# A change to a kernel

A Trainium2 kernel in Tile for eight cores. Each change is traced through the code before it is run; then its result is given, and at the end why.

## The inputs

From the reference program:

~~~python
kernel_name = 'mk_flamingo_gated_d2_seqx_r8_3b3645'
~~~

The reference program's inputs, by name, type and shape, before any split over the cores:

~~~text
x: bfloat16 [16, 100, 128]
ctx_1024: bfloat16 [16, 1444, 128]
g_xattn: bfloat16 [2]
g_ffn: bfloat16 [2]
L0_xattn_ln_m_w: bfloat16 [128]
L0_xattn_ln_m_b: bfloat16 [128]
L0_xattn_ln_l_w: bfloat16 [128]
L0_xattn_ln_l_b: bfloat16 [128]
L0_xattn_Wq: bfloat16 [128, 512]
L0_xattn_Wkv: bfloat16 [128, 1024]
L0_xattn_Wout: bfloat16 [512, 128]
L0_ffn_weight: bfloat16 [128, 128]
L0_ffn_aux_weight1: bfloat16 [128, 128]
L0_ffn_aux_weight2: bfloat16 [128, 128]
L0_ffn_bias: bfloat16 [128]
L1_xattn_Wq: bfloat16 [1024, 128]
L1_xattn_Wk: bfloat16 [1024, 128]
L1_xattn_Wv: bfloat16 [1024, 128]
L1_xattn_Wo: bfloat16 [128, 1024]
L1_xattn_bo: bfloat16 [128]
L1_ffn_W_in: bfloat16 [128, 128]
L1_ffn_in_norm_w: bfloat16 [128]
L1_ffn_Wr: bfloat16 [8, 128]
L1_ffn_expert_bias: bfloat16 [8]
L1_ffn_Wg: bfloat16 [8, 512, 128]
L1_ffn_Wu: bfloat16 [8, 512, 128]
L1_ffn_Wd: bfloat16 [8, 128, 512]
L1_ffn_enorm_w: bfloat16 [8, 128]
L1_ffn_out_norm_w: bfloat16 [128]
L1_ffn_W_out: bfloat16 [128, 128]
~~~

## The kernel

This version passes the check below.

~~~python
from contextlib import ExitStack
from concourse import mybir
F32 = mybir.dt.float32
BF = mybir.dt.bfloat16
AF = mybir.ActivationFunctionType
ALU = mybir.AluOpType
AX = mybir.AxisListType
NB = 2
NT = 100
D = 128
NK = 1444
MAIN = 1408
TAIL = NK - MAIN
NE = 8
FF = 512
EPS = 1e-5
REPS = 1.1920928955078125e-07
R128 = 128 ** 0.5
CORES = ("core_a", "core_b", "hbm")
def input_shard_spec():
    return {"x": (CORES, None, None), "ctx_1024": (CORES, None, None)}
def kernel(tc, ins, outs):
    nc = tc.nc
    with (
        tc.sbuf_pool(name="const", bufs=1) as cp,
        tc.sbuf_pool(name="work", bufs=2) as wk,
        tc.sbuf_pool(name="probs", bufs=6) as pp,
        tc.psum_pool(name="ps_m", bufs=2) as ps_m,
        nc.allow_low_precision(reason="bf16 matmul operands"),
    ):
        Kernel(tc, ins, outs[0], cp, wk, pp, ps_m).run()
class Fillers:
    def __init__(self):
        self.q = []
    def add(self, *gens):
        self.q.extend(gens)
    def advance(self, n):
        while n > 0 and self.q:
            try:
                next(self.q[0])
                n -= 1
            except StopIteration:
                self.q.pop(0)
    def drain(self):
        self.advance(10**9)
def mix(*gens):
    gens = list(gens)
    while gens:
        for g in list(gens):
            try:
                next(g)
                yield
            except StopIteration:
                gens.remove(g)
class Kernel:
    def __init__(self, tc, ins, out, cp, wk, pp, ps_m):
        self.tc, self.nc, self.ins, self.out = tc, tc.nc, ins, out
        self.cp, self.wk, self.pp = cp, wk, pp
        self.ps_m = ps_m
        self.fill = Fillers()
        self.safe = False
        self.qw1, self.x2T = {}, {}
    def m(self, shape, name, dtype=F32):
        return self.ps_m.tile(shape, dtype, tag="m", name=name)
    def s2(self, name):
        return self.ps_s.tile([128, 2, 512], F32, tag="s", name=name)
    def raw_col(self, name, eng):
        raw = self.cp.tile([128, 1], BF, name=name + "_raw")
        eng.dma_start(out=raw[:], in_=self.ins[name].rearrange("(d o) -> d o", o=1))
        return raw
    def row(self, name, n, eng):
        t = self.cp.tile([128, n], BF, name=name + "_r")
        src = self.ins[name]
        src = src[:, :].flatten() if len(src.shape) > 1 else src[:]
        eng.dma_start(out=t[:], in_=src.partition_broadcast(128))
        return t
    def cvt(self, r, name):
        t = self.cp.tile([128, 1], F32, name=name)
        self.nc.gpsimd.tensor_copy(out=t[:], in_=r[:])
        return t
    def load_ctx(self, b, eng, a, c):
        ctx = self.ins["ctx_1024"]
        if a < 11:
            eng.dma_start(
                out=self.ctx[b][:, a:c, :], in_=ctx[b, 0:MAIN, :].rearrange("(p j) d -> p j d", j=11)[:, a:c, :]
            )
        else:
            eng.dma_start(out=self.ctx[b][0:TAIL, 11, :], in_=ctx[b, MAIN:NK, :])
    def load_w1(self, n, eng):
        t = self.cp.tile([128, 8, D], BF, name="w1" + n)
        eng.dma_start(out=t[:], in_=self.ins["L1_xattn_" + n].rearrange("(k p) d -> p k d", p=128))
        self.w1[n] = t
    def startup(self):
        from concourse.masks import make_identity
        nc, cp, ins = self.nc, self.cp, self.ins
        sp, act, dve = nc.sync, nc.scalar, nc.vector
        names = {"wl": "L0_xattn_ln_l_w", "bl": "L0_xattn_ln_l_b", "wm": "L0_xattn_ln_m_w", "bm": "L0_xattn_ln_m_b"}
        self.idf = cp.tile([128, 128], F32, name="idf")
        make_identity(nc, self.idf[:])
        self.mhalf = cp.tile([128, 16], F32, name="mhalf")
        dve.memset(self.mhalf[:], -0.5)
        self.ctx = [cp.tile([128, 12, D], BF, name=f"ctx{b}") for b in range(NB)]
        self.ctxT = [cp.tile([128, 12, D], BF, name=f"ctxT{b}") for b in range(NB)]
        for b in range(NB):
            dve.memset(self.ctx[b][:, 11, :], 0.0)
        self.qTm = cp.tile([128, NB, 2, 4, NT], BF, name="qTm")
        for i in range(2):
            nc.gpsimd.memset(self.qTm[64 - 64 * i : 128 - 64 * i, :, i, :, :], 0.0)
        self.x100 = cp.tile([NT, NB, D], BF, name="x100")
        sp.dma_start(out=self.x100[:], in_=ins["x"].rearrange("b t d -> t b d"))
        self.load_ctx(0, act, 0, 4)
        raw = {"wm": self.raw_col(names["wm"], act)}
        self.wkv0 = cp.tile([128, 1024], BF, name="wkv0")
        sp.dma_start(out=self.wkv0[:], in_=ins["L0_xattn_Wkv"][:, :])
        self.wq0 = cp.tile([128, 512], BF, name="wq0")
        sp.dma_start(out=self.wq0[:], in_=ins["L0_xattn_Wq"][:, :])
        raw["wl"] = self.raw_col(names["wl"], sp)
        raw["bl"] = self.raw_col(names["bl"], sp)
        self.load_ctx(0, sp, 4, 11)
        self.load_ctx(0, sp, 11, 12)
        self.wm_r = self.row(names["wm"], D, sp)
        self.bm_r = self.row(names["bm"], D, sp)
        raw["bm"] = self.raw_col(names["bm"], sp)
        self.load_ctx(1, sp, 0, 11)
        self.load_ctx(1, sp, 11, 12)
        self.wl_r = self.row(names["wl"], D, sp)
        self.bl_r = self.row(names["bl"], D, sp)
        self.gx = self.row("g_xattn", 2, sp)
        self.gf = self.row("g_ffn", 2, sp)
        self.w1 = {}
        warm = cp.tile([128, 1], F32, name="warm")
        act.activation(out=warm[:], in_=self.mhalf[:, 0:1], func=AF.Exp)
        self.mvl = cp.tile([NT, NB, 2], F32, name="mv_lat")
        self.r2 = cp.tile([NT, NB], F32, name="r2")
        self.z = cp.tile([NT, NB, D], BF, name="zlat")
        self.lq = cp.tile([128, NB, NT], BF, name="lq")
        self.lk = cp.tile([128, NB, NT], BF, name="lk")
        self.kT = cp.tile([128, NB, 4, NT], BF, name="kT")
        self.qw = cp.tile([128, NB, 8, NT], BF, name="qw")
        self.lat = cp.tile([NT, NB, D], BF, name="lat")
        self.last_qw = {}
        self.idb = cp.tile([128, 128], BF, name="idb")
        self.ctx_alloc(0)
        self.ctx_alloc(1)
        st = cp.tile([NT, 6], F32, name="st_x0")
        dve.bn_stats(out=st[:], in_=self.x100[:, 0, :])
        dve.tensor_copy(out=self.idb[:], in_=self.idf[:])
        dve.bn_aggr(out=self.mvl[:, 0, :], in_=st[:])
        self.bn(0, 0)
        self.rsqrt(self.r2[:, 0:1], self.mvl[:, 0, 1:2], EPS * EPS, scale=1.0 + EPS)
        self.ctx_transpose(0, 0, act.copy)
        self.bn(0, 1)
        self.bn(0, 2)
        self.wm_c, self.wl_c, self.bl_c = (self.cvt(raw[k], k + "_c") for k in ("wm", "wl", "bl"))
        self.lat_z(0)
        wc = cp.tile([128, 128], BF, name="wc")
        dve.tensor_scalar(out=wc[:], in0=self.idf[:], scalar1=-1.0 / 128, scalar2=self.wm_c[:], op0=ALU.add, op1=ALU.mult)
        self.cw = cp.tile([128, 128], BF, name="cw")
        q = self.lat_q(0)
        next(q)
        self.bn(0, 3)
        pow0 = self.aggr(0, 0)
        self.wkT = cp.tile([128, 4, D], BF, name="wkT")
        t = self.m([128, 4, D], "wkT_ps")
        for k in range(4):
            nc.tensor.matmul(t[:, k, :], lhsT=self.wkv0[:, k * 128 : (k + 1) * 128], rhs=wc[:], start=True, stop=True)
        act.copy(out=self.wkT[:], in_=t[:])
        next(q)
        self.ctx_transpose(0, 4, act.copy)
        dve.scalar_tensor_tensor(out=self.cw[:], in0=self.idf[:], scalar=-1.0 / 128, in1=self.wm_r[:], op0=ALU.add, op1=ALU.mult)
        for j in range(4, 6):
            self.bn(0, j)
        for _ in q:
            pass
        self.qw_mm = self.last_mm
        self.bm_c = self.cvt(raw["bm"], "bm_c")
        self.bd = cp.tile([128, 1], F32, name="bd")
        nc.gpsimd.tensor_tensor(out=self.bd[:], in0=self.bl_c[:], in1=self.bm_c[:], op=ALU.subtract)
        self.bm_raw = raw["bm"]
        self.ctx_values(0, 0)
        for j in range(6, 8):
            self.bn(0, j)
        pow4 = self.aggr(0, 4)
        self.ctx_transpose(0, 8, act.copy)
        self.gates = [i.ins for i in (pow4, self.qw_mm, self.last_qw[0], self.last_qw[1])]
    def late_loads(self):
        nc, cp, ins = self.nc, self.cp, self.ins
        sp = nc.sync
        self.load_w1("Wq", sp)
        self.load_w1("Wk", sp)
        self.wout0 = cp.tile([128, 4, D], BF, name="wout0")
        sp.dma_start(out=self.wout0[:], in_=ins["L0_xattn_Wout"].rearrange("(k p) d -> p k d", p=128))
        self.f0 = []
        for i, n in enumerate(("L0_ffn_weight", "L0_ffn_aux_weight1", "L0_ffn_aux_weight2")):
            t = cp.tile([128, D], BF, name=f"f0_{i}")
            sp.dma_start(out=t[:], in_=ins[n][:, :])
            self.f0.append(t)
        self.fb0 = cp.tile([128, D], BF, name="fb0")
        nc.gpsimd.memset(self.fb0[:], 0.0)
        sp.dma_start(out=self.fb0[0:1, :], in_=ins["L0_ffn_bias"].rearrange("(o d) -> o d", o=1))
        bo_raw = self.raw_col("L1_xattn_bo", sp)
        self.load_w1("Wv", sp)
        self.woT1 = cp.tile([128, 8, D], BF, name="woT1")
        sp.dma_start_transpose(out=self.woT1[:], in_=ins["L1_xattn_Wo"][:, :])
        inw_raw = self.raw_col("L1_ffn_in_norm_w", sp)
        onw_raw = self.raw_col("L1_ffn_out_norm_w", sp)
        self.win = cp.tile([128, D], BF, name="win")
        sp.dma_start(out=self.win[:], in_=ins["L1_ffn_W_in"][:, :])
        self.wr = cp.tile([128, D], BF, name="wr")
        nc.gpsimd.memset(self.wr[:], 0.0)
        sp.dma_start(out=self.wr[0:NE, :], in_=ins["L1_ffn_Wr"][:, :])
        self.eb_r = self.row("L1_ffn_expert_bias", NE, sp)
        self.enw_r = self.row("L1_ffn_enorm_w", NE * D, sp)
        self.woutT = cp.tile([128, 1, D], BF, name="woutT")
        sp.dma_start_transpose(out=self.woutT[:], in_=ins["L1_ffn_W_out"][:, :])
        self.wgT = cp.tile([128, 1, NE * FF], BF, name="wgT")
        sp.dma_start_transpose(out=self.wgT[:], in_=ins["L1_ffn_Wg"].rearrange("e f d -> (e f) d"))
        self.wuT = cp.tile([128, 1, NE * FF], BF, name="wuT")
        sp.dma_start_transpose(out=self.wuT[:], in_=ins["L1_ffn_Wu"].rearrange("e f d -> (e f) d"))
        self.wdT = cp.tile([128, 4, NE * D], BF, name="wdT")
        sp.dma_start_transpose(out=self.wdT[:], in_=ins["L1_ffn_Wd"].rearrange("e d f -> (e d) f"))
        self.late_raw = dict(bo=bo_raw, inw=inw_raw, onw=onw_raw)
    def late_consts(self):
        nc, cp = self.nc, self.cp
        self.bd_r = cp.tile([128, D], F32, name="bd_r")
        nc.gpsimd.tensor_tensor(out=self.bd_r[:], in0=self.bl_r[:], in1=self.bm_r[:], op=ALU.subtract)
        self.bmb = cp.tile([128, NT], BF, name="bmb")
        nc.gpsimd.tensor_copy(out=self.bmb[:], in_=self.bm_raw[:].to_broadcast([128, NT]))
        self.ones = cp.tile([128, 128], BF, name="ones")
        nc.gpsimd.memset(self.ones[:], 1.0)
        self.sel = cp.tile([128, 256], BF, name="sel")
        nc.gpsimd.memset(self.sel[:], 0.0)
        nc.gpsimd.memset(self.sel[:, 127:128], 1.0)
        self.erow = cp.tile([128, 16, 128], BF, name="erow")
        nc.gpsimd.tensor_copy(out=self.erow[:], in_=self.idf[:, 0:16].unsqueeze(2).to_broadcast([128, 16, 128]))
        self.rd = [cp.tile([128, w], BF, name=f"rd{i}") for i, w in enumerate((NT, NT, 50, 50, 50, 50))]
        self.nrd = 0
        self.okc = cp.tile([128, 6], F32, name="okc")
        for t in self.rd:
            nc.gpsimd.memset(t[:], 1.0)
        self.cenf = cp.tile([128, D], F32, name="cenf")
        nc.gpsimd.tensor_scalar(out=self.cenf[:], in0=self.idf[:], scalar1=-1.0 / 128, scalar2=None, op0=ALU.add)
        self.tgx = cp.tile([128, 2], F32, name="tgx")
        nc.scalar.activation(out=self.tgx[:], in_=self.gx[:], func=AF.Tanh)
        self.tgf = cp.tile([128, 2], F32, name="tgf")
        nc.scalar.activation(out=self.tgf[:], in_=self.gf[:], func=AF.Tanh)
    def moe_bufs(self):
        cp = self.cp
        self.oT1, self.x3T, self.hTb, self.hTf, self.actb, self.ow = ([] for _ in range(6))
        for b in range(NB):
            for lst, name, shape, dt in (
                (self.oT1, "oT1", [128, 16, NT], BF), (self.x3T, "x3T", [128, NT], F32),
                (self.hTb, "hTb", [128, NT], BF), (self.hTf, "hTf", [128, NT], F32),
                (self.actb, "actb", [128, NE, 4, NT], BF), (self.ow, "ow", [128, NT], BF),
            ):
                lst.append(cp.tile(shape, dt, name=f"{name}_{b}"))
    def rsqrt(self, dst, src, eps, scale=None):
        nc = self.nc
        p, n = src.shape[0], src.shape[1]
        if scale is None:
            nc.vector.tensor_scalar(out=dst, in0=src, scalar1=eps, scalar2=None, op0=ALU.add)
        else:
            nc.vector.tensor_scalar(out=dst, in0=src, scalar1=scale, scalar2=eps, op0=ALU.mult, op1=ALU.add)
        return self.pow(dst)
    def pow(self, t):
        p, n = t.shape[0], t.shape[1]
        return self.nc.gpsimd.tensor_tensor(out=t, in0=t, in1=self.mhalf[0:p, 0:n], op=ALU.pow)
    def rpow(self, dst, src, eps):
        self.nc.gpsimd.tensor_scalar(out=dst, in0=src, scalar1=eps, scalar2=None, op0=ALU.add)
        return self.pow(dst)
    def stats(self, x, mv, tag):
        nc, wk = self.nc, self.wk
        st = wk.tile([128, 6], F32, name="st_" + tag, tag="st")
        p = x.shape[0]
        nc.vector.bn_stats(out=st[0:p, :], in_=x)
        nc.vector.bn_aggr(out=mv, in_=st[0:p, :])
    def norm_T(self, x, name):
        nc, wk = self.nc, self.wk
        mv = wk.tile([NT, 2], F32, name="mv_" + name, tag="mv")
        rs = wk.tile([NT, 1], F32, name="rs_" + name, tag="rs")
        self.stats(x, mv[:], name)
        self.rsqrt(rs[:], mv[:, 1:2], EPS)
        yield
        xn = wk.tile([NT, D], BF, name="xn", tag="xn")
        nc.vector.tensor_scalar(out=xn[:], in0=x, scalar1=mv[:, 0:1], scalar2=rs[:], op0=ALU.subtract, op1=ALU.mult)
        yield
        t = self.m([128, NT], "xT_ps", BF)
        nc.tensor.transpose(t[:], xn[:], self.idb[0:NT, 0:NT])
        xT = wk.tile([128, NT], BF, name="xT", tag="xT")
        nc.vector.tensor_copy(out=xT[:], in_=t[:])
        yield
        self.nT = xT
    def lat_stats(self, b):
        self.stats(self.x100[:, b, :], self.mvl[:, b, :], f"lat{b}")
        self.rsqrt(self.r2[:, b : b + 1], self.mvl[:, b, 1:2], EPS * EPS, scale=1.0 + EPS)
    def lat_z(self, b):
        self.nc.vector.tensor_scalar(
            out=self.z[:, b, :], in0=self.x100[:, b, :], scalar1=self.mvl[:, b, 0:1], scalar2=self.r2[:, b : b + 1],
            op0=ALU.subtract, op1=ALU.mult,
        )
    def lat_q(self, b):
        nc = self.nc
        zT = self.m([128, NT], "zT", BF)
        nc.tensor.transpose(zT[:], self.z[:, b, :], self.idb[0:NT, 0:NT])
        self.zT = zT
        nc.vector.tensor_scalar(
            out=self.lq[:, b, :], in0=zT[:], scalar1=self.wl_c[:], scalar2=self.bl_c[:], op0=ALU.mult, op1=ALU.add
        )
        yield
        t = self.m([128, 4, NT], "qT_ps")
        for k in range(4):
            nc.tensor.matmul(t[:, k, :], lhsT=self.wq0[:, k * 128 : (k + 1) * 128], rhs=self.lq[:, b, :], start=True, stop=True)
        nc.scalar.mul(out=self.qTm[0:64, b, 0, :, :], in_=t[0:64, :, :], mul=0.125)
        nc.vector.tensor_scalar(out=self.qTm[64:128, b, 1, :, :], in0=t[64:128, :, :], scalar1=0.125, scalar2=None, op0=ALU.mult)
        yield
        for i in range(2):
            t = self.m([128, 4, NT], "qw_ps")
            for k in range(4):
                mm = nc.tensor.matmul(t[:, k, :], lhsT=self.wkT[:, k, :], rhs=self.qTm[:, b, i, k, :], start=True, stop=True)
            eng = (nc.scalar.copy, nc.vector.tensor_copy)[i]
            self.last_mm = mm
            self.last_qw[i] = eng(out=self.qw[:, b, 4 * i : 4 * i + 4, :], in_=t[:])
            yield
    def lat_kv(self, b):
        nc = self.nc
        zT = self.m([128, NT], "zT", BF)
        nc.tensor.transpose(zT[:], self.z[:, b, :], self.idb[0:NT, 0:NT])
        nc.vector.tensor_scalar(
            out=self.lk[:, b, :], in0=zT[:], scalar1=self.wl_c[:], scalar2=self.bd[:], op0=ALU.mult, op1=ALU.add
        )
        yield
        t = self.m([128, 4, NT], "kT_ps")
        for k in range(4):
            nc.tensor.matmul(t[:, k, :], lhsT=self.wkv0[:, k * 128 : (k + 1) * 128], rhs=self.lk[:, b, :], start=True, stop=True)
        nc.vector.tensor_copy(out=self.kT[:, b, :, :], in_=t[:])
        yield
        nc.gpsimd.tensor_tensor(out=self.lat[:, b, :], in0=self.z[:, b, :], in1=self.wl_r[0:NT, :], op=ALU.mult)
        nc.gpsimd.tensor_tensor(out=self.lat[:, b, :], in0=self.lat[:, b, :], in1=self.bd_r[0:NT, :], op=ALU.add)
        yield
    def lat_b1(self):
        self.lat_stats(1)
        yield
        self.lat_z(1)
        yield
        yield from self.lat_q(1)
        yield from self.lat_kv(1)
    def ctx_transpose(self, b, j0, evac):
        nc = self.nc
        t = self.m([128, 4, 128], "cT_ps", BF)
        for j in range(j0, j0 + 4):
            nc.tensor.transpose(t[:, j - j0, :], self.ctx[b][:, j, :], self.idb[:])
        evac(out=self.ctxT[b][:, j0 : j0 + 4, :], in_=t[:])
    def ctx_alloc(self, b):
        cp = self.cp
        if b == 0:
            self.rstd, self.vz, self.cmv, self.cst = {}, {}, {}, {}
        self.cst[b] = cp.tile([128, 12, 6], F32, name=f"cst{b}")
        self.cmv[b] = cp.tile([128, 12, 2], F32, name=f"cmv{b}")
        self.rstd[b] = cp.tile([128, 12], F32, name=f"crs{b}")
        self.vz[b] = cp.tile([128, 12, D], BF, name=f"vz{b}")
    def bn(self, b, j):
        self.nc.vector.bn_stats(out=self.cst[b][:, j, :], in_=self.ctx[b][:, j, :])
    def aggr(self, b, j0):
        for j in range(j0, j0 + 4):
            self.nc.vector.bn_aggr(out=self.cmv[b][:, j, :], in_=self.cst[b][:, j, :])
        return self.rsqrt(self.rstd[b][:, j0 : j0 + 4], self.cmv[b][:, j0 : j0 + 4, 1], EPS)
    def ctx_stats(self, b, j0):
        for j in range(j0, j0 + 4):
            self.bn(b, j)
        self.aggr(b, j0)
    def ctx_values(self, b, j0):
        nc = self.nc
        t = self.m([128, 4, D], "v_ps")
        for j in range(j0, j0 + 4):
            nc.tensor.matmul(t[:, j - j0, :], lhsT=self.ctxT[b][:, j, :], rhs=self.cw[:], start=True, stop=True)
        nc.vector.tensor_tensor(
            out=self.vz[b][:, j0 : j0 + 4, :], in0=t[:], in1=self.rstd[b][:, j0 : j0 + 4].unsqueeze(2).to_broadcast([128, 4, D]),
            op=ALU.mult,
        )
    def ctx_gen(self, b, groups, transpose=True):
        nc = self.nc
        for j0 in groups:
            if transpose:
                self.ctx_transpose(b, j0, nc.scalar.copy)
            self.ctx_stats(b, j0)
            yield
            self.ctx_values(b, j0)
            yield
    def ctx_values_gen(self, b, j0):
        self.ctx_values(b, j0)
        yield
    def prep_w0(self):
        nc, cp = self.nc, self.cp
        wvT = cp.tile([128, 4, D], BF, name="wvT")
        t = self.m([128, 4, D], "wvT_ps", BF)
        for k in range(4):
            nc.tensor.transpose(t[:, k, :], self.wkv0[:, 512 + k * 128 : 512 + (k + 1) * 128], self.idb[:])
        nc.scalar.copy(out=wvT[:], in_=t[:])
        yield
        self.n0 = cp.tile([128, 8, D], BF, name="n0")
        for i in range(2):
            t = self.m([128, 4, D], "n0_ps")
            for k in range(4):
                sl = slice(64 * i, 64 * i + 64)
                nc.tensor.matmul(t[:, k, :], lhsT=wvT[sl, k, :], rhs=self.wout0[sl, k, :], start=True, stop=True)
            nc.scalar.copy(out=self.n0[:, 4 * i : 4 * i + 4, :], in_=t[:])
            yield
        t = self.m([128, D], "n0s_ps")
        for k in range(4):
            nc.tensor.matmul(t[:], lhsT=wvT[:, k, :], rhs=self.wout0[:, k, :], start=(k == 0), stop=(k == 3))
        self.n0s = cp.tile([128, D], BF, name="n0s")
        nc.vector.tensor_copy(out=self.n0s[:], in_=t[:])
        wT = cp.tile([128, 2, D], BF, name="ffT")
        t = self.m([128, 2, D], "ffT_ps", BF)
        nc.tensor.transpose(t[:, 0, :], self.f0[0][:], self.idb[:])
        nc.tensor.transpose(t[:, 1, :], self.f0[1][:], self.idb[:])
        nc.vector.tensor_copy(out=wT[:], in_=t[:])
        yield
        t = self.m([128, D], "a12_ps")
        nc.tensor.matmul(t[:], lhsT=wT[:, 1, :], rhs=self.f0[2][:], start=True, stop=True)
        a12 = cp.tile([128, D], BF, name="a12")
        nc.vector.tensor_copy(out=a12[:], in_=t[:])
        yield
        t = self.m([128, D], "wc0_ps")
        nc.tensor.matmul(t[:], lhsT=wT[:, 0, :], rhs=a12[:], start=True, stop=True)
        self.wc0 = cp.tile([128, D], BF, name="wc0")
        nc.vector.tensor_copy(out=self.wc0[:], in_=t[:])
        yield
    def heads1(self, dst, wa, wb, name):
        nc = self.nc
        for i in range(2):
            sl = slice(64 * i, 64 * i + 64)
            for k0 in (0, 4):
                t = self.m([128, 4, D], name)
                for k in range(k0, k0 + 4):
                    nc.tensor.matmul(t[:, k - k0, :], lhsT=wa[sl, k, :], rhs=wb[sl, k, :], start=True, stop=True)
                o = dst[:, i * 8 + k0 : i * 8 + k0 + 4, :]
                eng = nc.vector.tensor_copy if k0 and name == "n1_ps" else nc.scalar.copy
                eng(out=o, in_=t[:])
                yield
    def prep_m1(self):
        self.m1 = self.cp.tile([128, 16, D], BF, name="m1")
        yield from self.heads1(self.m1, self.w1["Wq"], self.w1["Wk"], "m1_ps")
        nc, cp = self.nc, self.cp
        self.bo_c = cp.tile([128, 1], F32, name="bo_c")
        nc.vector.tensor_scalar(out=self.bo_c[:], in0=self.late_raw["bo"][:], scalar1=self.tgx[:, 1:2], scalar2=None, op0=ALU.mult)
        yield
    def prep_n1(self):
        nc, cp = self.nc, self.cp
        self.n1 = cp.tile([128, 16, D], BF, name="n1")
        yield from self.heads1(self.n1, self.w1["Wv"], self.woT1, "n1_ps")
        t = self.m([128, D], "winT_ps", BF)
        nc.tensor.transpose(t[:], self.win[:], self.idb[:])
        wiT = cp.tile([128, D], F32, name="wiT")
        nc.vector.tensor_copy(out=wiT[:], in_=t[:])
        yield
        t = self.m([128, D], "cwin_ps")
        nc.tensor.matmul(t[:], lhsT=self.cenf[:], rhs=wiT[:], start=True, stop=True)
        self.cwin = cp.tile([128, D], F32, name="cwin")
        nc.vector.tensor_copy(out=self.cwin[:], in_=t[:])
        yield
        t = self.m([128, 128], "wrT_ps", BF)
        nc.tensor.transpose(t[:], self.wr[:], self.idb[:])
        self.wrT = cp.tile([128, NE], F32, name="wrT")
        nc.vector.tensor_copy(out=self.wrT[:], in_=t[:, 0:NE])
        self.inw_c = self.cvt(self.late_raw["inw"], "inw_c")
        ws = cp.tile([128, 1], F32, name="onw_s")
        nc.vector.scalar_tensor_tensor(
            out=ws[:], in0=self.late_raw["onw"][:], scalar=R128, in1=self.tgf[:, 1:2], op0=ALU.mult, op1=ALU.mult
        )
        self.woutS = cp.tile([128, D], BF, name="woutS")
        nc.vector.tensor_scalar(out=self.woutS[:], in0=self.woutT[:, 0, :], scalar1=ws[:], scalar2=None, op0=ALU.mult)
        yield
    def attend(self, steps, H, nq, oT, short=False):
        nc, wk, pp = self.nc, self.wk, self.pp
        hc = H // 2
        n = hc * nq
        ops = [self.ps_o.tile([128, n], F32, tag="o", name="o") for c in range(2)]
        accs = [
            wk.tile([128, 2, n], BF, name="accv", tag="accv"),
            wk.tile([128, 2, n], BF, name="accg", tag="accg"),
        ]
        last = len(steps) - 1
        pool_steps = {1, 4, 7} if H == 16 else {2, 5, 8}
        groups = [[i for i in range(len(steps)) if i not in pool_steps], sorted(pool_steps)]
        P = {}
        def add(i):
            g = int(i in pool_steps)
            lst, acc, eng = groups[g], accs[g], (nc.vector, nc.gpsimd)[g]
            k = lst.index(i)
            r = steps[i]["rows"]
            if k == 1:
                eng.tensor_tensor(out=acc[:], in0=P[lst[0]][:], in1=P[i][:], op=ALU.add)
            elif k > 1:
                eng.tensor_tensor(out=acc[0:r], in0=acc[0:r], in1=P[i][0:r], op=ALU.add)
        def pv(i):
            st = steps[i]
            kr = st["v"].shape[0]
            for c in range(2):
                nc.tensor.matmul(ops[c][:], lhsT=st["v"], rhs=P[i][0:kr, c, :], start=(i == 0), stop=(i == last))
            if not (short and i >= last - 1):
                add(i)
        if self.safe:
            bmx = self.row_max(steps, n)
        for i, st in enumerate(steps):
            P[i] = pp.tile([128, 2, n], BF, name="P", tag="P")
            s = self.s2("s")
            m = st["out"]
            for c in range(2):
                st["score"](s[0:m, c, 0:n], c)
            if self.safe:
                r = st["rows"]
                if r < m:
                    nc.vector.memset(P[i][:], 0.0)
                d = self.gp.tile([128, 2, n], F32, name="dif", tag="dif")
                nc.vector.scalar_tensor_tensor(
                    out=d[0:r], in0=s[0:r, :, 0:n], scalar=self.scale_of(st, r), in1=bmx[0:r], op0=ALU.mult, op1=ALU.subtract
                )
                nc.scalar.activation(out=P[i][0:r, :, :], in_=d[0:r], func=AF.Exp)
            else:
                kw = {} if st["scale"] is None else {"scale": st["scale"]}
                nc.scalar.activation(out=P[i][0:m, :, :], in_=s[0:m, :, 0:n], func=AF.Exp, **kw)
            if i > 0:
                pv(i - 1)
            yield
        pv(last)
        if not short:
            nc.vector.tensor_tensor(out=accs[0][:], in0=accs[0][:], in1=accs[1][:], op=ALU.add)
        parts = [(accs[0], 128)]
        if short:
            parts = [(accs[1], 128), (accs[0], 128), (P[last - 1], 128), (P[last], steps[last]["rows"])]
        osb = wk.tile([128, 2, n], BF, name="osb", tag="osb")
        nc.scalar.copy(out=osb[:, 0, :], in_=ops[0][:])
        nc.vector.tensor_copy(out=osb[:, 1, :], in_=ops[1][:])
        def finish():
            dps = self.m([128, nq], "den")
            for i, (acc, r) in enumerate(parts):
                acc = acc[:].rearrange("p c n -> p (c n)")
                for h in range(H):
                    nc.tensor.matmul(
                        dps[:], lhsT=self.sel[0:r, 127 - h : 255 - h], rhs=acc[0:r, h * nq : (h + 1) * nq],
                        start=(i == 0 and h == 0), stop=(i == len(parts) - 1 and h == H - 1),
                    )
            slot = self.nrd
            rd = self.rd[slot]
            self.nrd += 1
            nc.vector.reciprocal(out=rd[0:H, 0:nq], in_=dps[0:H, :])
            yield
            for c in range(2):
                r = self.m([128, n], "rbc")
                for h in range(hc):
                    nc.tensor.matmul(
                        r[:, h * nq : (h + 1) * nq], lhsT=self.erow[:, c * hc + h, :], rhs=rd[:, 0:nq], start=True, stop=True
                    )
                nc.vector.tensor_tensor(
                    out=oT[:, c * hc : (c + 1) * hc, :], in0=osb[:, c, :].rearrange("p (h q) -> p h q", h=hc),
                    in1=r[:].rearrange("p (h q) -> p h q", h=hc), op=ALU.mult,
                )
                yield
            if not self.safe and slot < 5:
                self.check(slot)
                yield
        self.fill.q.insert(0, finish())
    def scale_of(self, st, r):
        sc = st["scale"]
        return 1.0 if sc is None else sc if isinstance(sc, float) else sc[0:r]
    def row_max(self, steps, n):
        from concourse import bass_isa
        nc, gp = self.nc, self.gp
        mx = gp.tile([128, 2, n], F32, name="mx", tag="mx")
        nc.vector.memset(mx[:], -3.0e38)
        for st in steps:
            s = self.s2("s")
            m, r = st["out"], st["rows"]
            for c in range(2):
                st["score"](s[0:m, c, 0:n], c)
            nc.vector.scalar_tensor_tensor(
                out=mx[0:r], in0=s[0:r, :, 0:n], scalar=self.scale_of(st, r), in1=mx[0:r], op0=ALU.mult, op1=ALU.max
            )
        bmx = gp.tile([128, 2, n], F32, name="bmx", tag="bmx")
        nc.gpsimd.partition_all_reduce(bmx[:], mx[:], channels=128, reduce_op=bass_isa.ReduceOp.max)
        return bmx
    def attn0(self, b):
        nc = self.nc
        steps = []
        for j in range(12):
            def score(s, c, j=j):
                nc.tensor.matmul(s, lhsT=self.ctxT[b][:, j, :], rhs=self.qw[:, b, 4 * c : 4 * c + 4, :], start=True, stop=True)
            steps.append(dict(rows=128 if j < 11 else TAIL, out=128, score=score,
                              scale=self.rstd[b][:, j : j + 1], v=self.vz[b][:, j, :]))
        def score_lat(s, c):
            for k in range(4):
                nc.tensor.matmul(
                    s[:, k * NT : (k + 1) * NT], lhsT=self.kT[:, b, k, :],
                    rhs=self.qTm[:, b, c, k, :], start=True, stop=True,
                )
        steps.insert(11, dict(rows=NT, out=NT, score=score_lat, scale=None, v=self.lat[:, b, :]))
        self.oT0 = self.wk.tile([128, 8, NT], BF, name="oT0", tag="oT0")
        return self.attend(steps, 8, NT, self.oT0)
    def attn1(self, b, q0, q1, short=False):
        nc = self.nc
        steps = []
        for j in range(12):
            def score(s, c, j=j):
                nc.tensor.matmul(s, lhsT=self.ctxT[b][:, j, :], rhs=self.qw1[b][:, 8 * c : 8 * c + 8, q0:q1], start=True, stop=True)
            steps.append(dict(rows=128 if j < 11 else TAIL, out=128, score=score, scale=0.125, v=self.ctx[b][:, j, :]))
        return self.attend(steps, 16, q1 - q0, self.oT1[b][:, :, q0:q1], short)
    def post0(self, b, oT):
        nc, wk, cp = self.nc, self.wk, self.cp
        y = self.m([NT, D], "y0")
        for h in range(8):
            nc.tensor.matmul(y[:], lhsT=oT[:, h, :], rhs=self.n0[:, h, :], start=(h == 0), stop=False)
        nc.tensor.matmul(y[:], lhsT=self.bmb[:], rhs=self.n0s[:], start=False, stop=True)
        x1 = wk.tile([NT, D], F32, name="x1", tag="x1")
        nc.vector.scalar_tensor_tensor(
            out=x1[:], in0=y[:], scalar=self.tgx[0:NT, 0:1], in1=self.x100[:, b, :], op0=ALU.mult, op1=ALU.add
        )
        yield
        yield from self.norm_T(x1[:], f"f{b}")
        h = self.m([NT, D], "h0")
        nc.tensor.matmul(h[:], lhsT=self.nT[:], rhs=self.wc0[:], start=True, stop=False)
        nc.tensor.matmul(h[:], lhsT=self.ones[:, 0:NT], rhs=self.fb0[:], start=False, stop=True)
        th = wk.tile([NT, D], F32, name="th", tag="th")
        nc.scalar.activation(out=th[:], in_=h[:], func=AF.Tanh)
        yield
        x2 = wk.tile([NT, D], F32, name="x2", tag="x2")
        nc.vector.scalar_tensor_tensor(out=x2[:], in0=th[:], scalar=self.tgf[0:NT, 0:1], in1=x1[:], op0=ALU.mult, op1=ALU.add)
        yield
        yield from self.norm_T(x2[:], f"q{b}")
        if not self.safe:
            self.qw1[b] = cp.tile([128, 16, NT], BF, name=f"qw1_{b}")
            self.x2T[b] = cp.tile([128, NT], F32, name=f"x2T_{b}")
        qw = self.qw1[b]
        qT = self.nT
        for h0 in range(0, 16, 4):
            t = self.m([128, 4, NT], "qw1_ps")
            for k in range(4):
                nc.tensor.matmul(t[:, k, :], lhsT=self.m1[:, h0 + k, :], rhs=qT[:], start=True, stop=True)
            nc.vector.tensor_copy(out=qw[:, h0 : h0 + 4, :], in_=t[:])
            yield
        t = self.m([128, NT], "x2T_ps")
        nc.tensor.transpose(t[:], x2[:], self.idf[0:NT, 0:NT])
        x2T = self.x2T[b]
        nc.vector.tensor_scalar(out=x2T[:], in0=t[:], scalar1=self.bo_c[:], scalar2=None, op0=ALU.add)
        yield
    def chain(self, b):
        nc, wk = self.nc, self.wk
        n, q = NT, slice(0, NT)
        oT, x3T, hTb, hTf = (l[b] for l in (self.oT1, self.x3T, self.hTb, self.hTf))
        yT = self.m([128, n], "yT")
        for h in range(16):
            nc.tensor.matmul(yT[:], lhsT=self.n1[:, h, :], rhs=oT[:, h, q], start=(h == 0), stop=(h == 15))
        nc.vector.scalar_tensor_tensor(
            out=x3T[:, q], in0=yT[:], scalar=self.tgx[:, 1:2], in1=self.x2T[b][:, q], op0=ALU.mult, op1=ALU.add
        )
        yield
        u = self.m([NT, D], "u")
        nc.tensor.matmul(u[:], lhsT=x3T[:], rhs=self.cwin[:], start=True, stop=True)
        xt = self.m([NT, D], "x3n")
        nc.tensor.transpose(xt[:], x3T[:], self.idf[:])
        ss = wk.tile([NT, 1], F32, name="ss", tag="ss")
        junk = wk.tile([NT, D], BF, name="junk", tag="junk")
        nc.scalar.activation(out=junk[:], in_=u[:], func=AF.Square, accum_out=ss[:])
        mv = wk.tile([NT, 2], F32, name="mv3", tag="mv")
        self.stats(xt[:], mv[:], "m")
        x3 = wk.tile([NT, D], F32, name="x3", tag="x3")
        nc.vector.tensor_copy(out=x3[:], in_=xt[:])
        rs = wk.tile([NT, 1], F32, name="rsh", tag="rsh")
        nc.vector.tensor_scalar(out=rs[:], in0=mv[:, 1:2], scalar1=REPS, scalar2=REPS * EPS, op0=ALU.mult, op1=ALU.add)
        nc.vector.scalar_tensor_tensor(out=rs[:], in0=ss[:], scalar=1.0 / 128, in1=rs[:], op0=ALU.mult, op1=ALU.add)
        self.pow(rs[:])
        yield
        usb = wk.tile([NT, D], F32, name="usb", tag="usb")
        nc.vector.tensor_scalar(out=usb[:], in0=u[:], scalar1=rs[:], scalar2=None, op0=ALU.mult)
        yield
        hT = self.m([128, n], "hT_ps")
        nc.tensor.transpose(hT[:], usb[:], self.idf[0:NT, 0:NT])
        nc.vector.tensor_scalar(out=hTb[:, q], in0=hT[:], scalar1=self.inw_c[:], scalar2=None, op0=ALU.mult)
        nc.scalar.mul(out=hTf[:, q], in_=hT[:], mul=self.inw_c[:])
        yield
        gate = wk.tile([NT, NE], F32, name="gate", tag="gate")
        lg = self.m([NT, NE], "lg")
        nc.tensor.matmul(lg[:], lhsT=hTf[:], rhs=self.wrT[:], start=True, stop=True)
        lb = wk.tile([NT, NE], F32, name="lb", tag="lb")
        nc.vector.tensor_tensor(out=lb[:], in0=lg[:], in1=self.eb_r[0:NT, :], op=ALU.add)
        top = wk.tile([NT, NE], F32, name="top", tag="top")
        nc.vector.max(out=top[:], in_=lb[:])
        mk = wk.tile([NT, NE], F32, name="mk", tag="mk")
        nc.vector.tensor_scalar(out=mk[:], in0=lb[:], scalar1=top[:, 1:2], scalar2=R128, op0=ALU.is_ge, op1=ALU.mult)
        ml = wk.tile([NT, NE], F32, name="ml", tag="ml")
        sm = wk.tile([NT, 1], F32, name="sm", tag="sm")
        nc.vector.scalar_tensor_tensor(out=ml[:], in0=lg[:], scalar=-0.5 / R128, in1=mk[:], op0=ALU.mult, op1=ALU.mult)
        nc.vector.tensor_reduce(out=sm[:], in_=ml[:], axis=AX.X, op=ALU.add)
        tg = wk.tile([NT, NE], F32, name="tg", tag="tg")
        nc.scalar.activation(out=tg[:], in_=lg[:], func=AF.Tanh, bias=sm[:])
        nc.vector.scalar_tensor_tensor(out=gate[:], in0=tg[:], scalar=1.0, in1=mk[:], op0=ALU.add, op1=ALU.mult)
        self.moe_in[b] = (gate, x3)
        yield
    def moe(self, b, check_at=-1):
        nc, wk = self.nc, self.wk
        n, q = NT, slice(0, NT)
        hTb, actb = (l[b] for l in (self.hTb, self.actb))
        gate, _ = self.moe_in[b]
        oss = wk.tile([NT, NE], F32, name="oss", tag="oss")
        co = wk.tile([NT, NE], F32, name="co", tag="co")
        rw = wk.tile([NT, NE, D], BF, name="rw", tag="rw")
        dg = wk.tile([NT, NE, NT], BF, name="dg", tag="dg")
        def gu(e):
            g, u = (self.ps_g.tile([128, 4, n], F32, tag="g", name=f"gu{i}") for i in range(2))
            for t, w in ((g, self.wgT), (u, self.wuT)):
                for k in range(4):
                    o = e * FF + k * 128
                    self.last_mm = nc.tensor.matmul(t[:, k, :], lhsT=w[:, 0, o : o + 128], rhs=hTb[:], start=True, stop=True)
            a = wk.tile([128, 4, n], F32, name="am", tag="am", bufs=3)
            nc.scalar.activation(out=a[:], in_=g[:], func=AF.Silu)
            self.last_mult = nc.vector.tensor_tensor(out=actb[:, e, :, :], in0=a[:], in1=u[:], op=ALU.mult).ins
        oe = {}
        def down(e):
            oe[e] = t = self.ps_e.tile([NT, D], F32, tag="e", name="oe")
            for k in range(4):
                self.last_mm = nc.tensor.matmul(t[:], lhsT=actb[:, e, k, :], rhs=self.wdT[:, k, e * D : (e + 1) * D], start=(k == 0), stop=(k == 3))
            j2 = wk.tile([NT, D], BF, name="junk2", tag="junk2")
            nc.scalar.activation(out=j2[:], in_=t[:], func=AF.Square, accum_out=oss[:, e : e + 1])
            nc.vector.tensor_tensor(out=rw[:, e, :], in0=t[:], in1=self.enw_r[0:NT, e * D : (e + 1) * D], op=ALU.mult)
        def coef(a, c):
            self.rpow(co[:, a:c], oss[:, a:c], 128 * REPS)
            nc.gpsimd.tensor_tensor(out=co[:, a:c], in0=co[:, a:c], in1=gate[:, a:c], op=ALU.mult)
        def diag(a, c):
            for e in range(a, c):
                nc.vector.tensor_scalar(out=dg[:, e, :], in0=self.idb[0:NT, 0:NT], scalar1=co[:, e : e + 1], scalar2=None, op0=ALU.mult)
        gu(0)
        yield
        gu(1)
        yield
        for e in range(NE):
            down(e)
            if e + 2 < NE:
                gu(e + 2)
            if e == check_at:
                with self.tc.issue_after(self.last_mult):
                    self.check_all()
            if e == 2:
                coef(0, 3)
            if e == 4:
                diag(0, 3)
                coef(3, 5)
            if e == 6:
                diag(3, 5)
                coef(5, 7)
            yield
        coef(7, 8)
        diag(5, 8)
        yield
        self.moe_rw[b] = rw, dg
    def moe_out(self, b, after):
        nc, wk = self.nc, self.wk
        n = NT
        rw, dg = self.moe_rw[b]
        ow = self.ow[b]
        x3 = self.moe_in[b][1]
        with self.tc.issue_after(after):
            o = self.m([128, n], "moT")
            om = self.m([NT, D], "moN")
            for a, c in ((0, 5), (5, 7), (7, 8)):
                for e in range(a, c):
                    nc.tensor.matmul(o[:], lhsT=rw[:, e, :], rhs=dg[:, e, :], start=(e == 0), stop=(e == NE - 1))
                for e in range(a, c):
                    nc.tensor.matmul(om[:], lhsT=dg[:, e, :], rhs=rw[:, e, :], start=(e == 0), stop=(e == NE - 1))
        nc.vector.tensor_copy(out=ow[:], in_=o[:])
        s2 = wk.tile([NT, 1], F32, name="s2", tag="s2")
        j2 = wk.tile([NT, D], BF, name="junk2", tag="junk2")
        nc.scalar.activation(out=j2[:], in_=om[:], func=AF.Square, accum_out=s2[:])
        yield
        sh = self.m([NT, D], "shat")
        nc.tensor.matmul(sh[:], lhsT=ow[:], rhs=self.woutS[:], start=True, stop=True)
        ro = wk.tile([NT, 1], F32, name="ro", tag="ro")
        self.rpow(ro[:], s2[:], 4 * 128 * REPS)
        yield
        nc.vector.scalar_tensor_tensor(out=self.mine[:, b, :], in0=sh[:], scalar=ro[:], in1=x3[:], op0=ALU.mult, op1=ALU.add)
        yield
    def check(self, i):
        nc, wk = self.nc, self.wk
        t = self.rd[i]
        w = t.shape[1]
        lo = wk.tile([128, NT], F32, name="lo", tag="lo")
        nc.gpsimd.tensor_scalar(out=lo[:, 0:w], in0=t[:], scalar1=1.0e-30, scalar2=None, op0=ALU.is_ge)
        hi = wk.tile([128, NT], F32, name="hi", tag="hi")
        nc.gpsimd.tensor_scalar(out=hi[:, 0:w], in0=t[:], scalar1=1.0e25, scalar2=None, op0=ALU.is_le)
        nc.gpsimd.tensor_tensor(out=lo[:, 0:w], in0=lo[:, 0:w], in1=hi[:, 0:w], op=ALU.mult)
        nc.vector.tensor_reduce(out=self.okc[:, i : i + 1], in_=lo[:, 0:w], axis=AX.X, op=ALU.min)
    def check_all(self):
        nc, cp = self.nc, self.cp
        self.check(5)
        ok = cp.tile([128, 1], BF, name="ok")
        nc.vector.tensor_reduce(out=ok[:], in_=self.okc[:], axis=AX.X, op=ALU.min)
        t = self.m([1, 1], "okn")
        nc.tensor.matmul(t[:], lhsT=ok[:], rhs=self.ones[:, 0:1], start=True, stop=True)
        self.okn = cp.tile([1, 1], mybir.dt.int32, name="okn")
        nc.vector.tensor_copy(out=self.okn[:], in_=t[:])
    def again(self):
        self.safe = True
        self.nrd = 0
        fill = self.fill
        def go(*gens):
            for g in gens:
                for _ in g:
                    pass
                fill.drain()
        with self.tc.psum_pool(name="ps_s2", bufs=2) as self.ps_s, self.tc.psum_pool(name="ps_o2", bufs=2) as self.ps_o:
            for b in range(NB):
                go(self.attn0(b))
                go(self.post0(b, self.oT0))
            for b in range(NB):
                go(self.attn1(b, 0, 50), self.attn1(b, 50, 100))
        with self.tc.psum_pool(name="ps_g2", bufs=4) as self.ps_g, self.tc.psum_pool(name="ps_e2", bufs=2) as self.ps_e:
            for b in range(NB):
                go(self.chain(b), self.moe(b))
                go(self.moe_out(b, self.last_mm.ins))
    def stage(self, main, rate):
        owed = 0.0
        for _ in main:
            owed += rate
            k = int(owed)
            owed -= k
            self.fill.advance(k)
    def run(self):
        tc, nc, cp, fill = self.tc, self.nc, self.cp, self.fill
        self.mine = cp.tile([NT, NB, D], BF, name="mine")
        every = cp.tile([NT, 8, NB * D], BF, name="every")
        with tc.psum_pool(name="ps_s", bufs=2) as self.ps_s, tc.psum_pool(name="ps_o", bufs=2) as self.ps_o:
            ET = mybir.EngineType
            with tc.manual_schedule(engines={ET.SP, ET.PE, ET.DVE, ET.Activation, ET.Pool}):
                self.startup()
            self.late_loads()
            self.moe_bufs()
            self.moe_in, self.moe_rw = {}, {}
            with ExitStack() as es:
                for ins in self.gates:
                    es.enter_context(tc.issue_after(ins))
                self.late_consts()
                fill.add(
                    self.ctx_values_gen(0, 4), self.ctx_gen(0, (8,), False), self.lat_kv(0), self.lat_b1(),
                    self.ctx_gen(1, (0, 4, 8)), self.prep_w0(),
                )
                self.stage(self.attn0(0), 2.0)
                fill.add(mix(self.post0(0, self.oT0), self.prep_m1()))
                self.stage(self.attn0(1), 2.0)
            fill.drain()
            fill.add(mix(self.post0(1, self.oT0), self.prep_n1()))
            self.stage(self.attn1(0, 0, 50), 1.5)
            self.stage(self.attn1(0, 50, 100), 1.5)
            fill.drain()
            fill.add(self.chain(0))
            self.stage(self.attn1(1, 0, 50), 1.0)
            self.stage(self.attn1(1, 50, 100, True), 1.0)
            fill.drain()
        with tc.psum_pool(name="ps_g", bufs=4, reuse_waits="tile") as self.ps_g, tc.psum_pool(name="ps_e", bufs=2, reuse_waits="tile") as self.ps_e:
            tail = Fillers()
            tail.add(self.moe(0))
            for _ in self.chain(1):
                tail.advance(2)
            tail.drain()
            for i, _ in enumerate(self.moe(1, 5)):
                if i == 3:
                    tail.add(self.moe_out(0, self.last_mm.ins))
                if i > 3:
                    tail.advance(1)
            tail.add(self.moe_out(1, self.last_mm.ins))
            tail.drain()
        okn = nc.values_load(self.okn[0:1, 0:1], min_val=0, max_val=128)
        with tc.If(okn < 128, preferred_fallthrough_block=False):
            with tc.sbuf_pool(name="guard", bufs=1) as self.gp:
                self.again()
        mine = self.mine[:].rearrange("p g d -> p (g d)")
        with tc.collective(replica_groups=[list(range(8))], shared_outs=[every[:]], sems=1) as cc:
            (recv,) = cc.sems
            cc.remote_dma_broadcast_einops(every[:], mine, remote_sem=recv, repeat="R p f -> S p R f")
            cc.wait_inc(recv, 16, acquire=[every[:]])
        nc.sync.dma_start(
            out=self.out.rearrange("(r g) p d -> p r g d", r=8, g=NB),
            in_=every[:].rearrange("p r (g d) -> p r g d", g=NB),
        )
~~~

## The check

Each version is built for the chip and then run in the instruction-level simulator with its race detector on. The run must end, and the outputs must be finite and agree with the reference within bounds. A version can fail by a data race, a semaphore race, a deadlock, NaN or inf, wrong values, a read of memory that it has not written, or a refusal by the build. The simulator fills memory that was never written with NaN and refuses most reads of bytes that still belong to an earlier tile. Tile gives a tile its slot at its first write; tiles of one tag take their slots in the order in which the code first writes them, while other ready work may be reordered; a deadlock over slots is found when the kernel is built. The race detector takes semaphore waits and drains, with what follows from them, as order. Queue order serves between TensorE's matmuls and transposes, except in the row-tile case below; on another engine it does not order a compute instruction's write after an earlier compute instruction's read, whatever the distance. It also counts as data races, when nothing orders them, two engines on one PSUM bank and 32-partition quadrant, reads included; two matmuls from different row tiles of one tiling mode into one bank and quadrant; and two Pool instructions in which different Q7 cores both read or both write the same 16 partitions, the cores being counted from each operand's start partition. A wait on an engine's compute instruction covers its earlier compute instructions. Most reads of SBUF or PSUM bytes last written under another tensor's name are refused, padding included.

## Change 1, to the kernel above

~~~diff
--- before.py
+++ after.py
@@ -292,7 +292,7 @@
         self.nT = xT
     def lat_stats(self, b):
         self.stats(self.x100[:, b, :], self.mvl[:, b, :], f"lat{b}")
-        self.rsqrt(self.r2[:, b : b + 1], self.mvl[:, b, 1:2], EPS * EPS, scale=1.0 + EPS)
+        return self.rsqrt(self.r2[:, b : b + 1], self.mvl[:, b, 1:2], EPS * EPS, scale=1.0 + EPS)
     def lat_z(self, b):
         self.nc.vector.tensor_scalar(
             out=self.z[:, b, :], in0=self.x100[:, b, :], scalar1=self.mvl[:, b, 0:1], scalar2=self.r2[:, b : b + 1],
@@ -338,8 +338,6 @@
         nc.gpsimd.tensor_tensor(out=self.lat[:, b, :], in0=self.lat[:, b, :], in1=self.bd_r[0:NT, :], op=ALU.add)
         yield
     def lat_b1(self):
-        self.lat_stats(1)
-        yield
         self.lat_z(1)
         yield
         yield from self.lat_q(1)
@@ -367,7 +365,7 @@
     def ctx_stats(self, b, j0):
         for j in range(j0, j0 + 4):
             self.bn(b, j)
-        self.aggr(b, j0)
+        return self.aggr(b, j0)
     def ctx_values(self, b, j0):
         nc = self.nc
         t = self.m([128, 4, D], "v_ps")
@@ -489,10 +487,11 @@
             lst, acc, eng = groups[g], accs[g], (nc.vector, nc.gpsimd)[g]
             k = lst.index(i)
             r = steps[i]["rows"]
-            if k == 1:
-                eng.tensor_tensor(out=acc[:], in0=P[lst[0]][:], in1=P[i][:], op=ALU.add)
-            elif k > 1:
-                eng.tensor_tensor(out=acc[0:r], in0=acc[0:r], in1=P[i][0:r], op=ALU.add)
+            for c in (slice(0, 1), slice(1, 2)) if g else (slice(0, 2),):
+                if k == 1:
+                    eng.tensor_tensor(out=acc[:, c], in0=P[lst[0]][:, c], in1=P[i][:, c], op=ALU.add)
+                elif k > 1:
+                    eng.tensor_tensor(out=acc[0:r, c], in0=acc[0:r, c], in1=P[i][0:r, c], op=ALU.add)
         def pv(i):
             st = steps[i]
             kr = st["v"].shape[0]
@@ -580,7 +579,7 @@
         bmx = gp.tile([128, 2, n], F32, name="bmx", tag="bmx")
         nc.gpsimd.partition_all_reduce(bmx[:], mx[:], channels=128, reduce_op=bass_isa.ReduceOp.max)
         return bmx
-    def attn0(self, b):
+    def attn0(self, b, short=False):
         nc = self.nc
         steps = []
         for j in range(12):
@@ -596,7 +595,7 @@
                 )
         steps.insert(11, dict(rows=NT, out=NT, score=score_lat, scale=None, v=self.lat[:, b, :]))
         self.oT0 = self.wk.tile([128, 8, NT], BF, name="oT0", tag="oT0")
-        return self.attend(steps, 8, NT, self.oT0)
+        return self.attend(steps, 8, NT, self.oT0, short)
     def attn1(self, b, q0, q1, short=False):
         nc = self.nc
         steps = []
@@ -636,7 +635,8 @@
             t = self.m([128, 4, NT], "qw1_ps")
             for k in range(4):
                 nc.tensor.matmul(t[:, k, :], lhsT=self.m1[:, h0 + k, :], rhs=qT[:], start=True, stop=True)
-            nc.vector.tensor_copy(out=qw[:, h0 : h0 + 4, :], in_=t[:])
+            eng = nc.scalar.copy if h0 % 8 else nc.vector.tensor_copy
+            eng(out=qw[:, h0 : h0 + 4, :], in_=t[:])
             yield
         t = self.m([128, NT], "x2T_ps")
         nc.tensor.transpose(t[:], x2[:], self.idf[0:NT, 0:NT])
@@ -837,12 +837,15 @@
             with ExitStack() as es:
                 for ins in self.gates:
                     es.enter_context(tc.issue_after(ins))
+                pows = [self.ctx_stats(0, 8), self.lat_stats(1)]
+                for p in pows:
+                    es.enter_context(tc.issue_after(p.ins))
                 self.late_consts()
                 fill.add(
-                    self.ctx_values_gen(0, 4), self.ctx_gen(0, (8,), False), self.lat_kv(0), self.lat_b1(),
+                    self.ctx_values_gen(0, 4), self.ctx_values_gen(0, 8), self.lat_kv(0), self.lat_b1(),
                     self.ctx_gen(1, (0, 4, 8)), self.prep_w0(),
                 )
-                self.stage(self.attn0(0), 2.0)
+                self.stage(self.attn0(0, True), 2.0)
                 fill.add(mix(self.post0(0, self.oT0), self.prep_m1()))
                 self.stage(self.attn0(1), 2.0)
             fill.drain()
~~~

### Trace

1. The hunks, in order.
 - `lat_stats` returns the Pool `pow` on `r2[:, b:b+1]`. No buffer changes.
 - `lat_b1` loses `self.lat_stats(1)` and one yield, so it begins with `lat_z(1)`.
 - `ctx_stats` returns the `pow` of `aggr`.
 - `add` in `attend` splits each Pool add into two, over c = 0:1 and 1:2 of `acc` and `P` (tags `accg`, `P`).
 - `attn0` gains `short` and passes it to `attend`.
 - `post0` evacuates the `qw1_ps` chunks at h0 = 4 and 12 on ScalarE (tag `m` in PSUM, `qw1` in SBUF).
 - `run` calls `ctx_stats(0, 8)` and `lat_stats(1)` before `late_consts`, enters `issue_after` on both, replaces `ctx_gen(0, (8,), False)` by `ctx_values_gen(0, 8)`, and calls `attn0(0, True)`.

2. Who now writes `r2[:, 1:2]` and `mvl[:, 1, :]` before `lat_z(1)` reads them? `lat_stats(1)` in `run` does, through `bn_stats`, `bn_aggr`, `tensor_scalar` and `pow`. It is traced before `attn0(0)`, hence before any `lat_b1` step. Its input `x100` is loaded whole by one DMA in `startup`. Its `st` tile has tag `st`, and its only readers are the `bn_aggr` that follows. The operands and engines are the old ones, so the removed block leaves no reader without a writer.

3. Who writes `rstd[0][:, 8:12]`? `ctx_stats(0, 8)` runs `bn(0, 8..11)` and then `aggr(0, 8)`. Column 11 of `ctx[0]` was memset to 0.0 and its rows 0:36 loaded in `startup`; columns 8 to 10 come from `load_ctx(0, sp, 4, 11)`. All 128 rows of `cst`, `cmv` and `rstd` are therefore defined. `ctx_values(0, 8)` needs `ctxT[0][:, 8:12]`, which `ctx_transpose(0, 8, act.copy)` wrote in `startup`. Every input has an earlier writer.

4. Can the two new `issue_after` blocks close a cycle? Both pows are Pool instructions, so later Pool instructions in the `ExitStack` are placed behind them. The first pow waits on `aggr`'s DVE chain, which waits on DMAs and the `startup` gates. The second waits on DVE statistics of `x100`. Nothing in those chains reads `bd_r`, `bmb`, `ones`, `sel`, `erow`, `rd` or `cenf`, Pool products traced later. The edges point backward in trace order, so no cycle is formed.

5. The Pool split, traced for H = 8: `pool_steps` is {2, 5, 8}, so `groups[1]` = [2, 5, 8].
 - i = 2: k = 0, nothing.
 - i = 5: k = 1, two adds write `acc[:, 0:1]` and `acc[:, 1:2]` from `P[2]` and `P[5]`.
 - i = 8: k = 2, r = 128, two adds update the same halves in place.
 Together the halves cover [128, 2, 400]. Does a pair break the Pool rule on shared partitions? Every operand starts at partition 0, so core k handles 16k to 16k+15 in both, and no two different cores meet. The halves are disjoint bytes, and `P[2]` is held until its last reader. For the vector group the one slice 0:2 is the old operand. This closes.

6. The ScalarE evacuation: chunks h0 = 0, 8 go to DVE and 4, 12 to ScalarE, since 4 % 8 and 12 % 8 are both 4. `nc.scalar.copy` reads fp32 PSUM and writes bf16 SBUF, which the Trainium skill's PSUM page allows ScalarE to read. `m` tiles that are live at the same time occupy different banks, because the `m` tiles are each padded to one bank, and reuse waits on the tile's accessors. The writes into `qw` are disjoint. This closes too.

7. `attn0(0, True)`, the list of steps. Twelve context steps are appended, with j = 0..11; then `steps.insert(11, dict(rows=NT, out=NT, ...))`. The list has 13 entries, so `last` = 12. Index 10 is j = 10 (rows 128), index 11 is the latent step (rows 100, out 100), index 12 is j = 11 (rows 36, out 128).

8. The adds under `short`: `if not (short and i >= last - 1)` skips i = 11 and 12. The vector group is [0, 1, 3, 4, 6, 7, 9, 10, 11, 12], so indices 0 to 10 outside the Pool set enter `accs[0]`, with i = 1 writing all 128 rows. The final DVE add of both accumulators is skipped, and the denominator takes four parts instead.
 - `(accs[1], 128)`: written on 128 rows by step 5 above.
 - `(accs[0], 128)`: written on 128 rows.
 - `(P[last - 1], 128)`: `P[11]`, read on rows 0:128.
 - `(P[last], steps[last]["rows"])`: `P[12]`, read on rows 0:36, with 128 written.

9. Is `P[11]` written on all 128 rows? The first pass has `self.safe` False, so the only writer is
 `nc.scalar.activation(out=P[i][0:m, :, :], in_=s[0:m, :, 0:n], func=AF.Exp, **kw)` with `m = st["out"]` = NT = 100. The memset `nc.vector.memset(P[i][:], 0.0)` sits in the `self.safe` branch. Rows 100 to 127 of `P[11]` have no writer under that tile.
 The existing reader `pv(11)` takes `kr = st["v"].shape[0]`, and `v=self.lat[:, b, :]` has 100 rows, so that matmul stays in bounds. The old `add(11)` used r = 100. The new reader is the first to go past row 100.

10. The reader in `finish`: `lhsT=self.sel[0:r, 127 - h : 255 - h], rhs=acc[0:r, h * nq : (h + 1) * nq]` with r = 128 for the third part, for h = 0..7. The moving operand is rows 0:128 of `P[11]`, columns 0 to 799. The contraction runs over the partitions, so rows 100:127 do enter each product; column 127 of `sel` is 1.0 in all 128 rows and does not mask them.

11. What lies in those rows? Tag `P` has `bufs=6`. `P[0]` to `P[5]` are the kernel's first six tiles of the tag, so `P[11]`, the twelfth, takes a slot that an earlier tile filled over 128 rows. Those 28 rows still belong to that earlier tile, and the check refuses such a read. Had they been fresh they would be NaN, also unwritten memory.
 Why does the same `short` code serve `attn1`? There are 12 steps there, `last` = 11, and index 10 is a context step with out 128. The constant 128 fits that list and not this one.

12. Remaining places. Can holding `P[11]` and `P[12]` until `finish` block the `P` ring? `self.fill.q.insert(0, finish())` places it first, and the `stage` loop of `attn0(1)` begins advancing after its first step, when `P[0]` of that call has taken one of the four other slots. The denominator matmuls precede the first yield of `finish`, so the slots come free early. No slot deadlock follows. `again` calls `attn0(b)` with `short` False, so `short` leaves the safe path unchanged.

13. Weighing. Statistics, gates, Pool split and ScalarE evacuation all close. The one fault is the 128-row read of `P[11]`, where 100 rows were written. It lies on the unconditional path, is met on every schedule, and comes in the first attention's denominator, well before any wrong sum could reach an output. The forecast is a refused read of bytes of another tile.

Verdict before the run: it reads memory that it has not written, or goes out of bounds (chance of passing: 3 in 100).

### Result

The version read memory that it had not written, or went out of bounds.

~~~text
concourse.bass_interp.WorkerFailure: Worker process crashed during simulation: 1 (exit code 1), 2 (exit code 1), 3 (exit code 1), 4 (exit code 1), 5 (exit code 1), 6 (exit code 1), 7 (exit code 1), 8 (exit code 1)
Worker 1 raised RuntimeError: Attempt to read data for sbuf tensor P_609 (id: 119) accessed memory that's potentially conflicting with
- P_414 (line 505, id: 108)
(The other workers' errors are in this exception's `raised`, and on stderr.)
~~~

## Trying a fix

Step 9 found it: P_609 fits `P[11]`, written on 100 rows and read on 128 by `finish`; P_414 is likely the earlier tile still owning rows 100 to 127. The third part needs that step's own row count, 100 here and 128 in `attn1`.

~~~diff
--- before.py
+++ after.py
@@ -528,5 +528,5 @@
         parts = [(accs[0], 128)]
         if short:
-            parts = [(accs[1], 128), (accs[0], 128), (P[last - 1], 128), (P[last], steps[last]["rows"])]
+            parts = [(accs[1], 128), (accs[0], 128)] + [(P[i], steps[i]["rows"]) for i in (last - 1, last)]
         osb = wk.tile([128, 2, n], BF, name="osb", tag="osb")
         nc.scalar.copy(out=osb[:, 0, :], in_=ops[0][:])
~~~

The latent part now contracts 100 written rows, and all 100 latent keys still enter the denominator. The context part stays at 36 rows, and `attn1` keeps 128 and 36. No tile or instruction is added. The remaining risk is a second fault hidden by the early stop, in the moved statistics or the longer hold of `P[11]` and `P[12]`; both close on reading. Chance of passing: 90 in 100.

The patched version passed the check.

The run confirms that limiting the latent part to its 100 written rows closes the refused read; the patched version was not run on a chip. The patch cures the fault, adds no order and gives up no part of the change. The same line serves `attn1` with 128 and 36 as before, and no other printed place needs mending. The other hunks passed together, so none is proven alone.

## Why change 1 failed

The deciding rule, from the check's text, is that most reads of SBUF or PSUM bytes last written under another tensor's name are refused. Before the change, `short` served only `attn1`, whose index 10 is a context step with out 128, so the fixed 128 was true there.

A chip would be harmed: the matmul contracts over partitions and column 127 of `sel` is 1.0 on every row, so 28 rows of stale exponentials would enter the denominators (not run).

The trace in hindsight. The forecast was right. Steps 7 to 11 decided it, and they hold.

Steps 11 and 13 named another tile's bytes as the form of the failure, and the result shows it. The patched version keeps every other hunk, which agrees with steps 2 to 6 in the simulator. Its pass also agrees with step 12, that holding `P[11]` and `P[12]` until `finish` blocks no slot.

To carry over. When a flag is passed to a second caller of a helper, recompute every fixed row count in the flagged branch against the new caller's step list, and compare each read's rows with the rows its writer covers in a reused slot.
